# A change to a kernel

A Trainium2 kernel in raw Bass. Each change is traced through the code before it is run; then its result is given, and at the end why.

## The inputs

From the reference program:

~~~python
kernel_name = 'mk_early_fusion_embed_d2_tok_img1024_r4_2883b9'
~~~

The reference program's inputs, by name, type and shape:

~~~text
x: float32 [32, 96, 96, 3]
x_txt: int32 [32, 32]
L0_tok_W_proj: float32 [256, 768]
L0_tok_b_proj: float32 [256]
L0_tok_pos_emb: float32 [36, 256]
L0_txt_weights: float32 [1026, 256]
L0_attn_ln_gamma: float32 [256]
L0_attn_ln_beta: float32 [256]
L0_attn_Wq: float32 [32, 32]
L0_attn_bq: float32 [32]
L0_attn_Wk: float32 [32, 32]
L0_attn_bk: float32 [32]
L0_attn_Wv: float32 [32, 32]
L0_attn_bv: float32 [32]
L0_attn_Wp: float32 [32, 32]
L0_attn_u_bias: float32 [8, 32]
L0_attn_v_bias: float32 [8, 32]
L0_attn_Wo: float32 [256, 256]
L0_attn_bo: float32 [256]
L0_ffn_w1: float32 [1024, 256]
L0_ffn_conv_w: float32 [1024, 1, 3]
L0_ffn_conv_b: float32 [1024]
L0_ffn_w2: float32 [256, 1024]
L1_attn_qkv_w: float32 [48, 256]
L1_attn_qkv_b: float32 [48]
L1_attn_proj_w: float32 [256, 256]
L1_attn_proj_b: float32 [256]
L1_ffn_Wr: float32 [8, 256]
L1_ffn_br: float32 [8]
L1_ffn_W1: float32 [8, 1024, 256]
L1_ffn_b1: float32 [8, 1024]
L1_ffn_W2: float32 [8, 256, 1024]
L1_ffn_b2: float32 [8, 256]
~~~

## The kernel

This version passes the check below. Parts that the changes do not touch are left out, as marked.

~~~python
import numpy as np
import concourse.bass as bass
from concourse import mybir
from contextlib import ExitStack
F32 = mybir.dt.float32
BF16 = mybir.dt.bfloat16
I32 = mybir.dt.int32
U32 = mybir.dt.uint32
ALU = mybir.AluOpType
ACT = mybir.ActivationFunctionType
AX = mybir.AxisListType
RED = bass.bass_isa.ReduceOp
P = 128
B, S_IMG, S_TXT = 32, 36, 32
S = S_IMG + S_TXT
NTOK = B * S
D = 256
C = D // P
TILES = NTOK // P
# ... lines 20 to 41 left out
E = 8
MAX_TILES = (NTOK + E * (P - 1)) // P
DOWN_AFTER = 4
EPS = 1e-5
MAGIC = 1.5 * 2.0 ** 23
# ... lines 47 to 65 left out
def program(nc, a, out):
    ctx = ExitStack()
    with ctx:
        def sb(name, shape, dt=F32):
            return ctx.enter_context(nc.sbuf_tensor(name, shape, dt))
# ... lines 71 to 73 left out
        hT_t = sb("hT", [P, C * NTOK])
        yT_t = sb("yT", [P, C * NTOK])
# ... lines 76 to 130 left out
        r = Region(yT_t, 0, C * NTOK)
        tok_i = r.take([NTXT], I32, TAB)
# ... lines 133 to 148 left out
        var = sb("var", [P, TILES])
        ve = sb("ve", [P, TILES])
        rstd = sb("rstd", [P, TILES])
        amax = sb("amax", [P, TILES])
        qstep = sb("qstep", [P, TILES])
        qinv = sb("qinv", [P, TILES])
        r = Region(tm_t, 0, TILES * D)
        kbd = [r.take([C, HC * S]) for _ in range(DEEP)]
        qu = [r.take([C, S]) for _ in range(DEEP)]
        yst = [r.take([C, S]) for _ in range(DEEP)]
        qv = r.take([C, S])
        ctxn = r.take([H, DH], parts=S)
        ctxT = r.take([C, S])
        r = last_experts()
        pbd = r.take([C, HC * SP1])
        posp = [r.take([C, HC * SP1], parts=S) for _ in range(2)]
        poss = [r.take([C, HC * S], parts=S) for _ in range(2)]
        sx = [r.take([H, S], parts=S) for _ in range(2)]
        pr = [r.take([H, S], parts=S) for _ in range(2)]
        prT = r.take([H, S], parts=S)
        vaug = [r.take([H, DH + 1], parts=S) for _ in range(2)]
        rz = r.take([H], parts=S)
        mx = [r.take([H], parts=S) for _ in range(2)]
        r = Region(moe_w, DIAG_SLOT * WE, (DIAG_SLOT + 1) * WE)
        pe_bd = r.take([C, HC * SP1])
        wp_bd = r.take([P])
        r = last_experts()
        sv = [r.take([FJ, GN]) for _ in range(2)]
        si = r.take([FJ, GN], BF16)
        uu = [r.take([GB, S + 2]) for _ in range(len(UP_BANKS))]
        tt = {j: r.take([GB, S]) for j in range(FJ) if j not in PE_CHUNKS}
        am = [r.take([GN]) for _ in range(2)]
        r = Region(moe_w, DIAG_SLOT * WE, (DIAG_SLOT + 1) * WE)
        diag = r.take([len(PE_CHUNKS), 3, P])
        mr = [r.take([GN]) for _ in range(2)]
        mi = [r.take([GN]) for _ in range(2)]
        fo = [r.take([C, GN]) for _ in range(2)]
        ziT = yT_t[:, 0:NTOK].bitcast(BF16).rearrange("p (c n) -> p c n", c=C)
        rsb = yT_t[:, NTOK:2 * NTOK]
        wqkv = sb("wqkv", [P, C * 3 * HS])
        wqkv_v = wqkv[:, :].rearrange("p (c n) -> p c n", c=C)
        bq1 = sb("bq1", [HS, 1])
        bk1 = sb("bk1", [HS, 1])
        bv1 = sb("bv1", [S, HS])
        pj = sb("pj", [HS, D])
        pjb = sb("pjb", [P, C])
        cmask = sb("cmask", [S, S])
        pj_raw = carve_pj = Region(moe_w, RAW_SLOT * WE, (RAW_SLOT + 1) * WE).take([D, NREP], parts=HS)
        r = Region(tm_t, 0, TILES * D)
        y7 = [r.take([C, GN]) for _ in range(2)]
        q7 = [r.take([GN], parts=HS) for _ in range(2)]
        k7 = [r.take([GN], parts=HS) for _ in range(2)]
        v7 = [r.take([GB, HS], parts=S) for _ in range(2)]
        w7 = [r.take([GB, S], parts=S) for _ in range(2)]
        o7 = [r.take([GN], parts=HS) for _ in range(2)]
        wr = sb("wr", [P, C * E])
        br = sb("br", [P, E])
        lg = sb("lg", [P, TILES * E])
        lgv = lg[:, :].rearrange("p (t e) -> p t e", e=E)
        z3 = hT_t[:, :].rearrange("p (t d) -> p t d", t=TILES)
        r = Region(yT_t, 0, C * NTOK)
        zTs = [r.take([C, 2 * P]) for _ in range(2)]
        oh = r.take([TILES, E])
        ohb = r.take([TILES, E], BF16)
        rt = r.take([TILES, E])
        rcol = r.take([TILES])
        rev = r.take([E])
        thr = r.take([E, TILES])
        cmp_ = r.take([E, TILES])
        cntp = r.take([E])
        cntb = r.take([E], BF16)
        nt = r.take([E])
        tend = r.take([E])
        tst = r.take([E])
        it24 = r.take([MAX_TILES, E])
        te = r.take([MAX_TILES])
        triu = r.take([P], BF16)
# ... lines 226 to 231 stand in the diff
        r = Region(yT_t, 0, C * NTOK)
        xt = [r.take([D]) for _ in range(2)]
        xT = [r.take([D]) for _ in range(2)]
        h1 = r.take([FF])
        hTm = r.take([FJ, P])
        ysb = [r.take([D]) for _ in range(2)]
        b1s = [r.take([FJ]) for _ in range(2)]
        GATH = 6
        fg = z3
        ps = ctx.enter_context(nc.psum_tensor("ps", [P, 8, PSUM_W], F32))
        scr = [nc.dram_tensor(f"shift{i}", [H, S * SP1], F32, kind="Internal").ap() for i in range(2)]
        xs = nc.dram_tensor("sorted_rows", [MAX_TILES * P, D], F32, kind="Internal").ap()
        ys = nc.dram_tensor("sorted_out", [MAX_TILES * P, D], F32, kind="Internal").ap()
        (pool_past, sync_past, ld_emb, ld_txt, ld_ln, ld_at, ld_w12, ld_ff, ld_a1, ld_pj, ld_rt, ld_b2, ld_pe, ld_moe, ld_moe5, ld_moe467,
         consts, iotas, txt_step, posb_ok, emb_mm, emb_out, txt_mm, txt_out,
         ln_staged, ln_tokps, ln_tok, ln_bn, ln_ba, ln_mv, ln_ve, ln_rstd, ln_z, ln_zT, ln_out,
         q_z, q_amax, q_step, q_inv, q_mul, q_diag, q_bps,
         wq_abs, wq_sum, wq_mean, wq_inv, wq_a, wq_b, wq_done, pj_done) = [sem(n) for n in (
             "pool_past sync_past ld_emb ld_txt ld_ln ld_at ld_w12 ld_ff ld_a1 ld_pj ld_rt ld_b2 ld_pe ld_moe ld_moe5 ld_moe467 "
             "consts iotas txt_step posb_ok emb_mm emb_out txt_mm txt_out "
             "ln_staged ln_tokps ln_tok ln_bn ln_ba ln_mv ln_ve ln_rstd ln_z ln_zT ln_out "
             "q_z q_amax q_step q_inv q_mul q_diag q_bps "
             "wq_abs wq_sum wq_mean wq_inv wq_a wq_b wq_done pj_done").split()]
        (at_bias, at_pbps, at_pbd, at_y, at_qkps, at_qkv, at_vps, at_v, at_posps, at_posp, at_cps, at_s, at_mx,
         at_sub, at_p, at_pTps, at_pT, at_ctxps, at_rz, at_ctx, at_ctxTps, at_ctxT, at_wops, at_res, at_ones) = [
             sem(n) for n in (
                 "at_bias at_pbps at_pbd at_y at_qkps at_qkv at_vps at_v at_posps at_posp at_cps at_s at_mx "
                 "at_sub at_p at_pTps at_pT at_ctxps at_rz at_ctx at_ctxTps at_ctxT at_wops at_res at_ones").split()]
        (ff_pad, ff_diag, ff_cv, ff_mm, ff_u, ff_t1, ff_t2, ff_t3, ff_s, ff_am, ff_red, ff_mr, ff_mi, ff_mul, ff_si, ff_ops,
         ff_fo, ff_fo_free, ff_res) = [sem(n) for n in (
             "ff_pad ff_diag ff_cv ff_mm ff_u ff_t1 ff_t2 ff_t3 ff_s ff_am ff_red ff_mr ff_mi ff_mul ff_si ff_ops "
             "ff_fo ff_fo_free ff_res").split()]
        (a1_y, a1_qps, a1_kps, a1_q, a1_k, a1_vps, a1_v, a1_wps, a1_w, a1_ops, a1_o, a1_pps, a1_res) = [
            sem(n) for n in (
                "a1_y a1_qps a1_kps a1_q a1_k a1_vps a1_v a1_wps a1_w a1_ops a1_o a1_pps a1_res").split()]
        (z_kept, rt_c, rt_lgps, rt_lg, rt_step, rt_cntps, rt_pos, rt_te, rt_pps, rt_cb, sc_zero, sc_rows,
         mo_b1, mo_xTps, mo_xT, mo_h1ps, mo_h1a, mo_h1b, mo_hTps, mo_hTa, mo_hTb, mo_yps, mo_y,
         fin_add, fin_out, st_zero) = [
            sem(n) for n in (
                "z_kept rt_c rt_lgps rt_lg rt_step rt_cntps rt_pos rt_te rt_pps rt_cb sc_zero sc_rows "
                "mo_b1 mo_xTps mo_xT mo_h1ps mo_h1a mo_h1b mo_hTps mo_hTa mo_hTb mo_yps mo_y "
                "fin_add fin_out st_zero").split()]
        ld_patch = [sem(f"ld_patch{i}") for i in range(EG)]
        at_out = [sem(f"at_out{i}") for i in range(2)]
        at_in = [sem(f"at_in{i}") for i in range(2)]
        mo_xin = [sem(f"mo_xin{i}") for i in range(2)]
        mo_yout = [sem(f"mo_yout{i}") for i in range(2)]
        fin_in = [sem(f"fin_in{i}") for i in range(GATH)]
        block = ctx.enter_context(nc.Block())
        def tokps(par):
            return ps[:, par, :]
        def zTps(par):
            return ps[:, 2 + par, :]
        def pairs_then_last(e, step, last):
            step(0, 0, 2)
            step(1, 1, 2)
            with e.Fori(1, PAIRS // 2) as i:
                step(2 * i, 0, 2)
                step(2 * i + 1, 1, 2)
            last(PAIRS, 0, 1)
        def on_pe(g, j):
            return g * len(PE_CHUNKS) + sum(c <= j for c in PE_CHUNKS)
        def on_dve(g, j):
            return g * (FJ - len(PE_CHUNKS)) + sum(c <= j for c in range(FJ) if c not in PE_CHUNKS)
        def batches(e, part, order):
            def step(i, q):
                for name, lag in order:
                    b, turn = DEEP * i + q - lag, (DEEP // 2) * i + (q - lag) // 2
                    if not isinstance(b, int) or 0 <= b < B:
                        part[name](b, (q - lag) % DEEP, turn)
            for s in range(2 * DEEP):
                step(s // DEEP, s % DEEP)
            with e.Fori(2, B // DEEP) as i:
                for q in range(DEEP):
                    step(i, q)
            for s in range(B, B + LAG):
                step(s // DEEP, s % DEEP)
        @block.sync
        def _(sp):
            sp.dma_start(wproj, a["w_proj"]).then_inc(ld_emb, 16)
            for g in range(EG):
                sp.dma_start(patches[:, g], a["patches"][:, g]).then_inc(ld_patch[g], 16)
                if g == 0:
                    sp.dma_start(posb, a["pos"]).then_inc(ld_emb, 16)
                    sp.dma_start(bproj[:, :], a["b_proj"]).then_inc(ld_emb, 16)
            sp.dma_start(w1raw, a["w1"]).then_inc(ld_w12, 16)
            sp.dma_start(w2raw, a["w2"]).then_inc(ld_w12, 16)
            for t, n in ((gamma, "gamma"), (beta, "beta")):
                sp.dma_start(t[:, :], a[n]).then_inc(ld_ln, 16)
            for t, n in ((bqu, "u_bias"), (bqv, "v_bias"), (wsum[:, 0:1], "bq"), (bk0, "bk"), (bv0, "bv"),
                         (bo0, "bo"), (wq_bd, "wq"), (wk_bd, "wk"), (wv_bd, "wv"), (wo, "wo")):
                sp.dma_start(t[:, :], a[n]).then_inc(ld_at, 16)
            for t, n in ((convw, "conv_w"), (convb, "conv_b")):
                sp.dma_start(t[:, :], a[n]).then_inc(ld_ff, 16)
            for t, n in ((wqkv, "wqkv"), (bq1, "bq1"), (bk1, "bk1"), (bv1, "bv1"), (pjb, "pjb")):
                sp.dma_start(t[:, :], a[n]).then_inc(ld_a1, 16)
            for t, n in ((wr, "wr"), (br, "br"), (b1, "b1")):
                sp.dma_start(t[:, :], a[n]).then_inc(ld_rt, 16)
            for e in range(W_EARLY):
                sp.dma_start(moe_w[:, e * WE:(e + 1) * WE], a["moe_w"][:, e]).then_inc(ld_moe, 16)
            def scores_back(b, q, turn):
                par = q % 2
                wait(sp, at_s, b - 1)
                sp.sem_inc(sync_past, 1)
                sp.wait_ge(at_out[par], 16 * turn + 16)
                sp.dma_start(poss[par].rearrange("p a (h c) -> p (a h) c", c=S),
                             scr[par][:, S:S + S * S].rearrange("h (i c) -> i h c", c=S)).then_inc(at_in[par], 16)
            def scores_out(b, q, turn):
                par = q % 2
                wait(sp, at_in[par], 16 * turn)
                sp.sem_inc(sync_past, 1)
                sp.wait_ge(at_posp, b + 1)
                sp.dma_start(scr[par].rearrange("h (i c) -> i h c", c=SP1),
                             posp[par].rearrange("p a (h c) -> p (a h) c", c=SP1)).then_inc(at_out[par], 16)
            batches(sp, {"back": scores_back, "out": scores_out}, [("back", 2), ("out", 1)])
# ... lines 347 to 355 stand in the diff
            sp.wait_ge(ff_res, GROUPS)
            for e in (DIAG_SLOT, *range(RAW_SLOT + 1, E)):
                sp.dma_start(moe_w[:, e * WE:(e + 1) * WE], a["moe_w"][:, e]).then_inc(ld_moe467, 16)
            sp.dma_start(b2[:, :], a["b2"]).then_inc(ld_b2, 16)
            def rows_in(i, par):
                wait(sp, mo_xTps, i - 1)
                sp.dma_start(xt[par], xs[bass.ds(i * P, P), :]).then_inc(mo_xin[par], 16)
            def rows_out(i, par):
                sp.wait_ge(mo_y, i + 1)
                sp.dma_start(ys[bass.ds(i * P, P), :], ysb[par]).then_inc(mo_yout[par], 16)
            sp.wait_ge(sc_rows, 16 * TILES)
            rows_in(0, 0)
            rows_in(1, 1)
            with sp.Fori(0, MAX_TILES // 2 - 1) as i:
                for par in range(2):
                    rows_in(2 * i + 2 + par, par)
                    rows_out(2 * i + par, par)
            rows_out(MAX_TILES - 2, 0)
            rows_out(MAX_TILES - 1, 1)
            for t in range(TILES):
                sp.wait_ge(fin_add, t + 1)
                sp.dma_start(out[t * P:(t + 1) * P, :], tm[:, t]).then_inc(fin_out, 16)
            sp.wait_ge(fin_out, 16 * TILES)
        @block.gpsimd
        def _(gp):
            gp.iota(gidx, [[1, NTXT]], base=0, channel_multiplier=0,
                    allow_small_or_imprecise_dtypes=True).then_inc(iotas, 1)
            gp.iota(base.rearrange("p (b s) -> p b s", b=B), [[S_TXT, B], [0, S_TXT]], base=0,
                    channel_multiplier=0, allow_small_or_imprecise_dtypes=True).then_inc(iotas, 1)
            gp.iota(pid[:, :], [[0, 1]], base=0, channel_multiplier=1,
                    allow_small_or_imprecise_dtypes=True).then_inc(iotas, 1)
            gp.memset(ident[:, :], 0.0).then_inc(consts, 1)
            gp.memset(onesf[:, :], 1.0).then_inc(consts, 1)
            gp.memset(neg_half[:, :], -0.5).then_inc(consts, 1)
            gp.memset(hmask[:, :], 1.0).then_inc(consts, 1)
            gp.memset(cmask[:, :], 1.0).then_inc(consts, 1)
            gp.wait_ge(consts, 5)
            gp.affine_select(out=ident[:, :], in_=ident[:, :], compare_op=ALU.not_equal, fill=1.0,
                             base=0, pattern=[[-1, P]], channel_multiplier=1).then_inc(consts, 1)
            gp.affine_select(out=cmask[:, :], in_=cmask[:, :], compare_op=ALU.is_ge, fill=0.0,
                             base=0, pattern=[[1, S]], channel_multiplier=-1).then_inc(consts, 1)
            gp.affine_select(out=hmask[:, :], in_=hmask[:, :], compare_op=ALU.is_ge, fill=0.0,
                             base=0, pattern=[[-DH, HC]], channel_multiplier=1).then_inc(consts, 1)
            gp.wait_ge(consts, 8)
            gp.affine_select(out=hmask[:, :], in_=hmask[:, :], compare_op=ALU.is_ge, fill=0.0,
                             base=DH - 1, pattern=[[DH, HC]], channel_multiplier=-1).then_inc(consts, 1)
            gp.tensor_copy(identb[:, :], ident[:, :]).then_inc(consts, 1)
            def past(gp):
                gp.sem_inc(pool_past, 1)
            def ln_rstd_all(k):
                for part, (lo, hi) in enumerate(PARTS):
                    n = 2 * k + part + 1
                    gp.wait_ge(ln_mv, n)
                    if k == 0:
                        gp.tensor_scalar(ve[:, lo:hi], var[:, lo:hi], 1.0 + EPS, EPS * EPS,
                                         ALU.mult, ALU.add).then_inc(ln_ve, 1)
                    else:
                        gp.tensor_scalar(ve[:, lo:hi], var[:, lo:hi], EPS, None, ALU.add).then_inc(ln_ve, 1)
                    gp.wait_ge(ln_ve, n)
                    gp.tensor_tensor(rstd[:, lo:hi], ve[:, lo:hi], neg_half[:, lo:hi], ALU.pow).then_inc(ln_rstd, 1)
            ln_rstd_all(0)
            for par in range(2):
                gp.memset(vaug[par][:, :, DH:DH + 1], 1.0).then_inc(at_ones, 1)
            def y_slice(b, q, turn):
                wait(gp, at_vps, b - 3)
                gp.tensor_copy(yst[q], yT[:, :, bass.ds(b * S, S)]).then_inc(at_y, 1)
            def weight_sums(b, q, turn):
                if isinstance(b, int) and b == 2:
                    for n in range(2):
                        gp.wait_ge(wq_abs, n + 1)
                        gp.partition_all_reduce(wsum[:, 2 + n:3 + n], w1m[:, n:n + 1], P,
                                                RED.add).then_inc(wq_sum, 1)
            def subtract_max(b, q, turn):
                gp.wait_ge(at_mx, b + 1)
                gp.tensor_tensor(sx[q % 2], sx[q % 2], mx[q % 2].unsqueeze(2).to_broadcast([S, H, S]),
                                 ALU.subtract).then_inc(at_sub, 1)
            gp.wait_ge(ln_out, LN_STEPS)
            batches(gp, {"y": y_slice, "sub": subtract_max, "weights": weight_sums},
                    [("y", 0), ("sub", 3), ("weights", 0)])
            gp.wait_ge(wq_done, 2)
            gp.memset(zeros, 0.0).then_inc(st_zero, 1)
            gp.wait_ge(ld_ff, 32)
            gp.wait_ge(at_pbd, 2)
            for n, j in enumerate(PE_CHUNKS):
                for k in range(3):
                    ins = gp.tensor_scalar(diag[:, n, k], ident[:, :], convw[:, 3 * j + k:3 * j + k + 1], None,
                                           ALU.mult)
            ins.then_inc(ff_diag, 1)
            ln_rstd_all(1)
            def step_diagonal(u, par, n):
                wait(gp, q_bps, u - 1)
                past(gp)
                for m in range(n):
                    ins = gp.tensor_tensor(stage[par][:, m * P:(m + 1) * P], ident[:, :],
                                           qstep[:, bass.ds(2 * u + m, 1)].to_broadcast([P, P]), ALU.mult)
                ins.then_inc(q_diag, 1)
            gp.wait_ge(q_step, 1)
            gp.wait_ge(ln_tokps, 2 * LN_STEPS)
            pairs_then_last(gp, step_diagonal, step_diagonal)
            for u in uu:
                gp.memset(u[:, :, 0:1], 0.0)
                gp.memset(u[:, :, S + 1:S + 2], 0.0).then_inc(ff_pad, 1)
            def quantise(g, par):
                gp.wait_ge(ff_am, g + 1)
                wait(gp, ff_fo, g - 1)
                past(gp)
                gp.partition_all_reduce(mr[par], am[par], P, RED.absmax).then_inc(ff_red, 1)
                gp.wait_ge(ff_red, g + 1)
                past(gp)
                gp.tensor_scalar(mr[par], mr[par], EPS, 1.0 / 127.0, ALU.max, ALU.mult).then_inc(ff_mr, 1)
                if isinstance(g, int) and g == GROUPS - 1:
                    return
                gp.wait_ge(ff_mi, g + 1)
                gp.tensor_tensor(sv[par], sv[par], mi[par].unsqueeze(1).to_broadcast([P, FJ, GN]),
                                 ALU.mult).then_inc(ff_mul, 1)
            def ff_add(g, par):
                gp.wait_ge(ff_fo, g + 1)
                gp.tensor_tensor(hT[:, :, bass.ds(g * GN, GN)], hT[:, :, bass.ds(g * GN, GN)], fo[par],
                                 ALU.add).then_inc(ff_res, 1)
                gp.wait_ge(ff_res, g + 1)
                gp.sem_inc(ff_fo_free, 1)
            gp.sem_inc(ff_fo_free, 2)
            quantise(0, 0)
            def two_groups(i):
                quantise(2 * i + 1, 1)
                ff_add(2 * i, 0)
                quantise(2 * i + 2, 0)
                ff_add(2 * i + 1, 1)
            two_groups(0)
            with gp.Fori(1, GROUPS // 2 - 1) as i:
                two_groups(i)
            quantise(GROUPS - 1, 1)
            ff_add(GROUPS - 2, 0)
            ff_add(GROUPS - 1, 1)
            ln_rstd_all(2)
            ln_rstd_all(3)
            gp.wait_ge(rt_lg, LN_STEPS)
            gp.iota(rev, [[-1, E]], base=E, channel_multiplier=0,
                    allow_small_or_imprecise_dtypes=True).then_inc(rt_c, 1)
            gp.iota(thr, [[0, E], [P, TILES]], base=0, channel_multiplier=0,
                    allow_small_or_imprecise_dtypes=True).then_inc(rt_c, 1)
            gp.iota(it24, [[1, MAX_TILES], [0, E]], base=0, channel_multiplier=0,
                    allow_small_or_imprecise_dtypes=True).then_inc(rt_c, 1)
            gp.memset(onesb, 1.0).then_inc(rt_c, 1)
            gp.wait_ge(rt_c, 4)
            gp.affine_select(out=triu, in_=onesb, compare_op=ALU.is_gt, fill=0.0, base=0,
# ... lines 502 to 508 stand in the diff
            def bias_slice(i, par):
                e = gp.value_load(tei[0:1, bass.ds(i, 1)], min_val=0, max_val=E - 1)
                wait(gp, mo_hTa, i - 1)
                wait(gp, mo_hTb, i - 1)
                past(gp)
                gp.tensor_copy(b1s[par], b1[:, bass.ds(e * FJ, FJ)]).then_inc(mo_b1, 1)
            gp.wait_ge(rt_te, 1)
            bias_slice(0, 0)
            bias_slice(1, 1)
            with gp.Fori(1, MAX_TILES // 2) as i:
# ... lines 519 to 526 stand in the diff
                                      bass.IndirectOffsetOnAxis(ap=posu[:, t:t + 1], axis=0)
                                      ).then_inc(fin_in[t % GATH], 16)
        @block.scalar
        def _(act):
            act.dma_start(tok_i, a["x_txt"]).then_inc(ld_txt, 16)
            act.dma_start(tab, a["table"]).then_inc(ld_emb, 16)
            act.dma_start(wp_bd, a["wp"]).then_inc(ld_pe, 16)
            act.dma_start(pe_bd, a["pe_bd"]).then_inc(ld_pe, 16)
            for m in range(4):
                c, half = m // 2, m % 2
                act.wait_ge(txt_mm, m + 1)
                dst = hT[:, c].rearrange("p (b s) -> p b s", s=S)[:, half * B // 2:(half + 1) * B // 2, S_IMG:S]
                act.activation(dst, ps[:, 4 + m, 0:PSUM_W].rearrange("p (b s) -> p b s", s=S_TXT),
                               ACT.Copy).then_inc(txt_out, 1)
            for c in range(C):
                act.wait_ge(at_pbps, c + 1)
                act.activation(pbd[:, c], ps[:, 4 + c, 0:HC * SP1], ACT.Copy).then_inc(at_pbd, 1)
            def evac_tok(k):
                def step(u, par, n):
                    g = k * LN_STEPS + u
                    act.wait_ge(ln_tokps, g + 1)
                    act.activation(tm_t[:, bass.ds(u * 2 * D, n * D)], tokps(par)[:, 0:n * D],
                                   ACT.Copy).then_inc(ln_tok, 1)
                pairs_then_last(act, step, step)
            def evac_zT(k):
                def step(u, par, n):
                    g = k * LN_STEPS + u
                    act.wait_ge(ln_zT, g + 1)
                    w = n * P
                    if k == 0:
                        for c in range(C):
                            ins = act.activation(yT[:, c, bass.ds(u * 2 * P, w)], zTps(par)[:, c * w:(c + 1) * w],
                                                 ACT.Identity, bias=beta[:, c:c + 1], scale=gamma[:, c:c + 1])
                    elif k == 1:
                        src = zTps(par).bitcast(BF16)[:, 0:C * w].rearrange("p (c n) -> p c n", c=C)
                        act.activation(ziT[:, :, bass.ds(u * 2 * P, w)], src, ACT.Copy)
                        act.wait_ge(q_bps, u + 1)
                        ins = act.activation(rsb[:, bass.ds(u * 2 * P, w)], ps[:, 4 + par, 0:w], ACT.Copy,
                                             scale=w1m[:, 0:1])
                    elif k == 2:
                        src = zTps(par)[:, 0:C * w].rearrange("p (c n) -> p c n", c=C)
                        ins = act.activation(yT[:, :, bass.ds(u * 2 * P, w)], src, ACT.Copy)
                    else:
                        wait(act, rt_lgps, u - 1)
                        src = zTps(par)[:, 0:C * w].rearrange("p (c n) -> p c n", c=C)
                        ins = act.activation(zTs[par][:, :, 0:w], src, ACT.Copy)
                    ins.then_inc(ln_out, 1)
                    if k == 3:
                        act.activation(hT_t[:, bass.ds(u * 2 * D, n * D)], z[par][:, 0:n * D],
                                       ACT.Copy).then_inc(z_kept, 1)
                pairs_then_last(act, step, step)
            act.wait_ge(ld_ln, 32)
            act.wait_ge(emb_out, EG * C)
            evac_tok(0)
            evac_zT(0)
            def exps(b, q, turn):
                act.wait_ge(at_sub, b + 1)
                wait(act, at_pTps, b - 1)
                act.activation(pr[q % 2], sx[q % 2], ACT.Exp, scale=1.0 / D ** 0.5).then_inc(at_p, 1)
            def evac_v(b, q, turn):
                act.wait_ge(at_vps, b + 1)
                wait(act, at_ctxps, b - 1)
                act.activation(vaug[q % 2][:, :, 0:DH], ps[0:S, 1, 0:D].rearrange("p (h d) -> p h d", h=H),
                               ACT.Copy).then_inc(at_v, 1)
            def evac_ctxT(b, q, turn):
                act.wait_ge(at_ctxTps, b + 1)
                wait(act, at_wops, b)
                act.activation(ctxT, ps[:, 0, 0:C * S].rearrange("p (c n) -> p c n", c=C), ACT.Identity,
                               bias=bv0[:, 0:1]).then_inc(at_ctxT, 1)
            def evac_pT(b, q, turn):
                act.wait_ge(at_pTps, b + 1)
                wait(act, at_ctxps, b)
                act.activation(prT.rearrange("p (a h) c -> p a (h c)", a=C), ps[0:S, 6:8, 0:HC * S],
                               ACT.Copy).then_inc(at_pT, 1)
            def evac_pos(b, q, turn):
                act.wait_ge(at_posps, b + 1)
                wait(act, at_out[q % 2], 16 * turn)
                act.activation(posp[q % 2], ps[0:S, 2:4, 0:HC * SP1], ACT.Copy).then_inc(at_posp, 1)
# ... lines 605 to 687 left out
            with act.Fori(1, MAX_TILES // 2 - 1) as i:
                expert_step(2 * i, 0)
                expert_step(2 * i + 1, 1)
            expert_step(MAX_TILES - 2, 0)
            expert_step(MAX_TILES - 1, 1, more=False)
        @block.vector
        def _(dve):
# ... lines 695 to 704 left out
            step(dve.scalar_tensor_tensor(sepv, tokf, 4.0, gidx, ALU.is_equal, ALU.mult))
# ... lines 706 to 708 left out
            step(dve.scalar_tensor_tensor(padv, tokf, 1.0, padv, ALU.is_equal, ALU.mult))
# ... lines 710 to 716 left out
            step(dve.scalar_tensor_tensor(runs, runs, 1.0, runp, ALU.add, ALU.mult))
# ... lines 718 to 733 left out
            def ternary_part(b, q, turn):
# ... lines 735 to 743 left out
                elif b == 2:
                    dve.wait_ge(wq_sum, 2)
                    dve.tensor_scalar(w1m[:, :], wsum[:, 2:4], 1.0 / (D * FF), EPS, ALU.mult,
# ... lines 747 to 749 left out
                elif b == 3:
                    dve.wait_ge(wq_inv, 1)
                    for n, raw in enumerate((w1raw, w2raw)):
                        dve.tensor_scalar(raw, raw, wsum[:, n:n + 1], MAGIC, ALU.mult, ALU.add).then_inc(wq_a, 1)
                elif b in (4, 5):
                    dve.wait_ge(wq_a, n + 1)
                    dve.tensor_scalar(raw, raw, -MAGIC, -1.0, ALU.add, ALU.max).then_inc(wq_b, 1)
# ... lines 757 to 771 left out
            def moments(k, part):
# ... lines 773 to 780 left out
                dve.scalar_tensor_tensor(m[:, 3], m[:, 1], 0.25, m[:, 1], ALU.mult, ALU.mult)
                dve.tensor_scalar(mean[:, lo:hi], m[:, 2], 0.5, None, ALU.mult).then_inc(ln_ba, 1)
                dve.wait_ge(ln_ba, n + 2)
                dve.scalar_tensor_tensor(var[:, lo:hi], m[:, 0], 1.0 / D, m[:, 3], ALU.mult,
# ... lines 785 to 801 left out
            def normalise(k):
                def step(u, par, n):
# ... lines 804 to 807 left out
                    for m in range(n):
                        t = 2 * u + m
                        dst = z[par][:, m * D:(m + 1) * D]
                        ins = dve.tensor_scalar(dst, tm_t[:, bass.ds(t * D, D)], mean[:, bass.ds(t, 1)],
                                                rstd[:, bass.ds(t, 1)], ALU.subtract, ALU.mult)
# ... lines 813 to 830 left out
            def norm_ctx(b, q, turn):
# ... lines 832 to 836 left out
                dve.tensor_tensor(ctxn, c_ps[:, :, 0:DH], rz.unsqueeze(2).to_broadcast([S, H, DH]),
                                  ALU.mult).then_inc(at_ctx, 1)
            def evac_qk(b, q, turn):
# ... lines 840 to 845 left out
                for c in range(C):
                    k_ps = ps[:, 0, (C + c) * S:(C + c + 1) * S]
                    ins = dve.scalar_tensor_tensor(
                        kbd[q][:, c].rearrange("p (h n) -> p h n", h=HC),
                        k_ps.unsqueeze(1).to_broadcast([P, HC, S]), bk0[:, 0:1],
                        hmask[:, :].unsqueeze(2).to_broadcast([P, HC, S]), ALU.add, ALU.mult)
# ... lines 852 to 875 left out
            def z_tiles(i, n):
                for m in range(n):
                    t = 4 * i + m
                    x = tm_t[:, bass.ds(t * D, D)]
                    dve.tensor_scalar(x, x, mean[:, bass.ds(t, 1)], rstd[:, bass.ds(t, 1)],
                                      ALU.subtract, ALU.mult).then_inc(q_z, 1)
# ... lines 882 to 889 left out
            dve.tensor_scalar(qstep[:, :], amax[:, :], EPS, 1.0 / 127.0, ALU.max, ALU.mult).then_inc(q_step, 1)
# ... lines 891 to 893 left out
            def quant_step(u, par, n):
                g = LN_STEPS + u
                for m in range(n):
                    t = 2 * u + m
                    x = tm_t[:, bass.ds(t * D, D)]
                    ins = dve.tensor_scalar(x, x, qinv[:, bass.ds(t, 1)], MAGIC, ALU.mult, ALU.add)
# ... lines 900 to 902 left out
                dve.tensor_scalar(zb[par][:, 0:n * D], tm_t[:, bass.ds(u * 2 * D, n * D)], -MAGIC, None,
# ... lines 904 to 906 left out
            def dequant(g, j):
# ... lines 908 to 913 left out
                dve.tensor_tensor(uu[j % 4][:, :, 1:S + 1], ps[:, UP_BANKS[j % 4], 0:GN].rearrange("p (b s) -> p b s", b=GB),
                                  rsb[:, bass.ds(g * GN, GN)].rearrange("p (b s) -> p b s", b=GB),
                                  ALU.mult).then_inc(ff_u, 1)
            def taps(g, j):
                n = on_dve(g, j)
                dve.wait_ge(ff_t1, n)
                dve.scalar_tensor_tensor(tt[j], uu[j % 4][:, :, 0:S], convw[:, 3 * j:3 * j + 1], tt[j],
                                         ALU.mult, ALU.add).then_inc(ff_t2, 1)
                dve.wait_ge(ff_t2, n)
                dve.scalar_tensor_tensor(tt[j], uu[j % 4][:, :, 2:S + 2], convw[:, 3 * j + 2:3 * j + 3], tt[j],
                                         ALU.mult, ALU.add).then_inc(ff_t3, 1)
# ... lines 925 to 931 left out
            def round_si(g, gpar):
                dve.wait_ge(ff_mul, g + 1)
                wait(dve, ff_ops, g)
                dve.tensor_scalar(si, sv[gpar], MAGIC, -MAGIC, ALU.add, ALU.add).then_inc(ff_si, 1)
            def ff_out(g, gpar):
                dve.wait_ge(ff_ops, g + 1)
                wait(dve, ff_fo_free, g + 1)
                for c in range(C):
                    ins = dve.scalar_tensor_tensor(fo[gpar][:, c], ps[:, 4 + c, 0:GN], w1m[:, 1:2], mr[gpar],
                                                   ALU.mult, ALU.mult)
# ... lines 942 to 980 left out
            dve.tensor_tensor(sv[1], sv[1], mi[1].unsqueeze(1).to_broadcast([P, FJ, GN]),
                              ALU.mult).then_inc(ff_mul, 1)
# ... lines 983 to 996 left out
            pair_in(7, 8)
            pair_stats(7, 8)
            moments(2, 1)
            normalise(2)
            def y_group(g, par):
                dve.tensor_copy(y7[par], yT[:, :, bass.ds(g * GN, GN)]).then_inc(a1_y, 1)
            def evac_v7(g, par):
                dve.wait_ge(a1_vps, g + 1)
                wait(dve, a1_ops, g - 1)
                dve.tensor_tensor(v7[par], ps[0:S, 2, 0:GB * HS].rearrange("p (b d) -> p b d", b=GB),
                                  bv1[:, :].unsqueeze(1).to_broadcast([S, GB, HS]), ALU.add).then_inc(a1_v, 1)
            def mask7(g, par):
                dve.wait_ge(a1_wps, g + 1)
                dve.tensor_tensor(w7[par], ps[0:S, 3, 0:GN].rearrange("p (b n) -> p b n", b=GB),
                                  cmask[:, :].unsqueeze(1).to_broadcast([S, GB, S]), ALU.mult).then_inc(a1_w, 1)
            def add7(g, par):
                dve.wait_ge(a1_pps, g + 1)
                for c in range(C):
                    dst = hT[:, c, bass.ds(g * GN, GN)]
                    ins = dve.scalar_tensor_tensor(dst, ps[:, 5 + c, 0:GN], pjb[:, c:c + 1], dst,
                                                   ALU.add, ALU.add)
                ins.then_inc(a1_res, 1)
            def step7(s, par, more=True):
                mask7(s - 1, 1 - par)
                evac_v7(s, par)
                if more:
                    y_group(s + 1, 1 - par)
                add7(s - 1, 1 - par)
            dve.wait_ge(ln_out, 3 * LN_STEPS)
            y_group(0, 0)
            y_group(1, 1)
            dve.wait_ge(ld_a1, 80)
            evac_v7(0, 0)
            step7(1, 1)
            with dve.Fori(1, GROUPS // 2 - 1) as i:
                for par in range(2):
                    step7(2 * i + par, par)
            step7(GROUPS - 2, 0)
            step7(GROUPS - 1, 1, more=False)
            mask7(GROUPS - 1, 1)
            add7(GROUPS - 1, 1)
            dve.wait_ge(a1_res, GROUPS)
            gather_stats(3)
            dve.wait_ge(ln_staged, 4 * LN_STEPS)
            normalise(3)
            dve.wait_ge(ld_rt, 48)
            dve.wait_ge(rt_lgps, LN_STEPS)
            dve.tensor_tensor(lgv, ps[:, 4, 0:TILES * E].rearrange("p (t e) -> p t e", e=E),
                              br[:, :].unsqueeze(1).to_broadcast([P, TILES, E]), ALU.add).then_inc(rt_lg, LN_STEPS)
            n[0] = 0
            def rstep(ins):
                n[0] += 1
                ins.then_inc(rt_step, 1)
                dve.wait_ge(rt_step, n[0])
            dve.wait_ge(rt_c, 5)
            dve.wait_ge(rt_lg, LN_STEPS)
            rstep(dve.tensor_reduce(rcol, lgv, AX.X, ALU.max))
            rstep(dve.tensor_tensor(rt, lgv, rcol.unsqueeze(2).to_broadcast([P, TILES, E]), ALU.is_equal))
            rstep(dve.tensor_tensor(rt, rt, rev.unsqueeze(1).to_broadcast([P, TILES, E]), ALU.mult))
            rstep(dve.tensor_reduce(rcol, rt, AX.X, ALU.max))
            rstep(dve.tensor_tensor(oh, rev.unsqueeze(1).to_broadcast([P, TILES, E]),
                                    rcol.unsqueeze(2).to_broadcast([P, TILES, E]), ALU.is_equal))
            dve.tensor_copy(ohb, oh)
            rstep(dve.tensor_reduce(cntp, oh.rearrange("p t e -> p e t"), AX.X, ALU.add))
            dve.tensor_copy(cntb, cntp).then_inc(rt_cb, 1)
            dve.wait_ge(rt_cntps, 1)
            rstep(dve.tensor_copy(nt, ps[:, 5, 0:E]))
            rstep(dve.tensor_tensor(cmp_, nt.unsqueeze(2).to_broadcast([P, E, TILES]), thr, ALU.is_gt))
            rstep(dve.tensor_reduce(nt, cmp_, AX.X, ALU.add))
            rstep(dve.tensor_tensor_scan(tend, onesf[:, 0:E], nt, 0.0, ALU.mult, ALU.add))
            rstep(dve.tensor_tensor(tst, tend, nt, ALU.subtract))
            rstep(dve.tensor_scalar(tst, tst, float(P), None, ALU.mult))
            dve.wait_ge(rt_pps, 1)
            rstep(dve.tensor_tensor(rt, ps[:, 6, 0:TILES * E].rearrange("p (t e) -> p t e", e=E),
                                    tst.unsqueeze(1).to_broadcast([P, TILES, E]), ALU.add))
            rstep(dve.tensor_tensor(rt, rt, oh, ALU.mult))
            rstep(dve.tensor_reduce(rcol, rt, AX.X, ALU.add))
# ... lines 1074 to 1079 stand in the diff
                wait(dve, mo_hTps, i)
                dve.tensor_copy(h1[:, PSUM_W:FF], ps[:, 1, :]).then_inc(mo_h1b, 1)
            def relu_b(i, par):
                dve.wait_ge(mo_hTps, i + 1)
                dve.wait_ge(mo_b1, i + 1)
                for j in range(FJ // 2, FJ):
                    ins = dve.tensor_scalar(hTm[:, j], ps[:, 3, (j - FJ // 2) * P:(j - FJ // 2 + 1) * P],
                                            b1s[par][:, j:j + 1], 0.0, ALU.add, ALU.max)
                ins.then_inc(mo_hTb, 1)
            def out_y(i, ii, par):
                e = dve.value_load(tei[0:1, bass.ds(i, 1)], min_val=0, max_val=E - 1)
                dve.wait_ge(mo_yps, i + 1)
                wait(dve, mo_yout[par], 16 * ii)
                dve.tensor_tensor(ysb[par], ps[:, 4 + par, 0:D], b2[:, bass.ds(e * D, D)],
                                  ALU.add).then_inc(mo_y, 1)
            dve.wait_ge(rt_te, 1)
            dve.wait_ge(ld_b2, 16)
            evac_h(0, 0)
            relu_b(0, 0)
            evac_h(1, 1)
            out_y(0, 0, 0)
            relu_b(1, 1)
            def two_tiles(i):
                for par in range(2):
                    s = 2 * i + par
                    evac_h(s, par)
                    out_y(s - 1, i + par - 1, 1 - par)
                    relu_b(s, par)
            two_tiles(1)
            with dve.Fori(2, MAX_TILES // 2) as i:
                two_tiles(i)
            out_y(MAX_TILES - 1, MAX_TILES // 2 - 1, 1)
            for t in range(TILES):
                dve.wait_ge(fin_in[t % GATH], 16 * (t // GATH + 1))
                dve.tensor_tensor(tm[:, t], tm[:, t], fg[:, t], ALU.add).then_inc(fin_add, 1)
        @block.tensor
        def _(pe):
            pe.wait_ge(ld_emb, 64)
            for g in range(EG):
                pe.wait_ge(ld_patch[g], 16)
                for c in range(C):
                    m = g * C + c
                    wait(pe, emb_out, m - 3)
                    for k in range(KP):
                        ins = pe.matmul(ps[:, m % 4, 0:EGN], wproj[:, k, c * P:(c + 1) * P],
                                        patches[:, g, k], start=(k == 0), stop=(k == KP - 1))
                    ins.then_inc(emb_mm, 1)
            pe.wait_ge(txt_step, 11)
            for m in range(4):
                c, half = m // 2, m % 2
                pe.matmul(ps[:, 4 + m, 0:PSUM_W], tab[:, c * P:(c + 1) * P],
                          sepv[:, half * PSUM_W:(half + 1) * PSUM_W], start=True, stop=True).then_inc(txt_mm, 1)
            pe.wait_ge(ld_pe, 32)
            pe.wait_ge(txt_out, 4)
            for c in range(C):
                pe.matmul(ps[:, 4 + c, 0:HC * SP1], wp_bd, pe_bd[:, c], start=True, stop=True).then_inc(at_pbps, 1)
            def to_tokens(k):
                def step(u, par, n):
                    g = k * LN_STEPS + u
                    pe.wait_ge(ln_staged, g + 1)
                    wait(pe, ln_tok, g - 1)
                    for m in range(n):
                        for c in range(C):
                            ins = pe.transpose(tokps(par)[:, m * D + c * P:m * D + (c + 1) * P],
                                               stage[par][:, c * n * P + m * P:c * n * P + (m + 1) * P],
                                               ident[:, :])
                    ins.then_inc(ln_tokps, 1)
                if k != 2:
                    pairs_then_last(pe, step, step)
                else:
                    for u in range(DOWN_AFTER):
                        step(u, u % 2, 2)
                    down(GROUPS - 1)
                    for u in range(DOWN_AFTER, LN_STEPS):
                        step(u, u % 2, 2 if u < PAIRS else 1)
            def to_features(k):
                def step(u, par, n):
# ... lines 1157 to 1395 left out
            def up_e(i, par):
                e = pe.value_load(tei[0:1, bass.ds(i, 1)], min_val=0, max_val=E - 1)
# ... lines 1398 to 1415 left out
            def down_e(i, par):
                e = pe.value_load(tei[0:1, bass.ds(i, 1)], min_val=0, max_val=E - 1)
# ... lines 1418 to 1445 left out
            with pe.Fori(2, MAX_TILES // 2 - 1) as i:
                two_tiles(i)
            s = MAX_TILES - 2
            up_e(s, 0)
            down_e(s - 1, 1)
            rows_T(s + 1, MAX_TILES // 2 - 1, 1)
# ... lines 1452 to 1456 left out
def lay_out(i):
# ... lines 1458 to 1461 left out
    def heads(w):
        m = np.zeros((P, P), w.dtype)
# ... lines 1464 to 1470 left out
    pe = np.zeros((S, D), np.float32)
    pe[:, 0::2] = np.sin(pos * div)
    pe[:, 1::2] = np.cos(pos * div)
    pe_bd = np.zeros((P, C, HC, SP1), np.float32)
# ... lines 1475 to 1517 left out
def kernel(**inputs):
# ... lines 1519 to 1527 left out
    out = nc.dram_tensor("out_rows", (NTOK, D), F32, kind="ExternalOutput").ap()
# ... lines 1529 to 1531 left out
~~~

## The check

Each version is built for the chip and then run in the instruction-level simulator with its race detector on. The run must end, and the outputs must be finite and agree with the reference within bounds. A version can fail by a data race, a semaphore race, a deadlock, NaN or inf, wrong values, a read of memory that it has not written, or a refusal by the build. The simulator fills memory that was never written with NaN and refuses most reads of bytes that still belong to an earlier tile. The race detector takes semaphore waits and drains, with what follows from them, as order. Queue order serves between TensorE's matmuls and transposes, except in the row-tile case below; on another engine it does not order a compute instruction's write after an earlier compute instruction's read, whatever the distance. It also counts as data races, when nothing orders them, two engines on one PSUM bank and 32-partition quadrant, reads included; two matmuls from different row tiles of one tiling mode into one bank and quadrant; and two Pool instructions in which different Q7 cores both read or both write the same 16 partitions, the cores being counted from each operand's start partition. A wait on an engine's compute instruction covers its earlier compute instructions. Most reads of SBUF or PSUM bytes last written under another tensor's name are refused, padding included.

## Change 1, to the kernel above

~~~diff
--- before.py
+++ after.py
@@ -226,6 +226,7 @@
         onesb = r.take([P], BF16)
         posu = sb("posu", [P, TILES], U32)
         tei = sb("tei", [1, MAX_TILES], I32)
+        used = sb("used", [1, 2], I32)
         zeros = Region(moe_w, RAW_SLOT * WE, (RAW_SLOT + 1) * WE).take([MAX_TILES // 3 * D])
         b2 = wi
         b1 = sb("b1", [P, E * FJ])
@@ -347,9 +348,10 @@
             sp.wait_ge(st_zero, 1)
             for n in range(3):
                 k = MAX_TILES // 3 * P
-                sp.dma_start(xs[n * k:(n + 1) * k, :].rearrange("(p t) d -> p (t d)", p=P),
-                             zeros).then_inc(sc_zero, 16)
-            sp.wait_ge(sc_zero, 48)
+                for rows in (xs, ys):
+                    sp.dma_start(rows[n * k:(n + 1) * k, :].rearrange("(p t) d -> p (t d)", p=P),
+                                 zeros).then_inc(sc_zero, 16)
+            sp.wait_ge(sc_zero, 96)
             sp.dma_start(pj_raw, a["pj"]).then_inc(ld_pj, 16)
             sp.wait_ge(pj_done, 1)
             sp.dma_start(moe_w[:, RAW_SLOT * WE:(RAW_SLOT + 1) * WE], a["moe_w"][:, RAW_SLOT]).then_inc(ld_moe5, 16)
@@ -502,7 +504,7 @@
                              pattern=[[1, P]], channel_multiplier=-1).then_inc(rt_c, 1)
             gp.wait_ge(rt_pos, 1)
             gp.wait_ge(z_kept, LN_STEPS)
-            gp.wait_ge(sc_zero, 48)
+            gp.wait_ge(sc_zero, 96)
             for t in range(TILES):
                 gp.indirect_dma_start(xs, bass.IndirectOffsetOnAxis(ap=posu[:, t:t + 1], axis=0),
                                       z3[:, t], None).then_inc(sc_rows, 16)
@@ -519,8 +521,11 @@
                 bias_slice(2 * i, 0)
                 bias_slice(2 * i + 1, 1)
             gp.wait_ge(sc_rows, 16 * TILES)
-            gp.wait_ge(mo_yout[0], 16 * MAX_TILES // 2)
-            gp.wait_ge(mo_yout[1], 16 * MAX_TILES // 2)
+            counts = [gp.value_load(used[0:1, par:par + 1], min_val=8 * (NTOK // P), max_val=8 * MAX_TILES)
+                      for par in range(2)]
+            for par in range(2):
+                gp.wait_ge(mo_yout[par], counts[par])
+            past(gp)
             for t in range(TILES):
                 wait(gp, fin_add, t - GATH + 1)
                 gp.indirect_dma_start(fg[:, t], None, ys,
@@ -1074,6 +1079,10 @@
             dve.tensor_copy(posu[:, :], rcol).then_inc(rt_pos, 1)
             rstep(dve.tensor_tensor(it24, it24, tend.unsqueeze(1).to_broadcast([P, MAX_TILES, E]), ALU.is_ge))
             rstep(dve.tensor_reduce(te, it24, AX.X, ALU.add))
+            for par in range(2):
+                rstep(dve.tensor_scalar(cntp[0:1, par:par + 1], tend[0:1, E - 1:E], 8.0, 8.0 * (1 - par), ALU.mult,
+                                        ALU.add))
+            dve.tensor_scalar(used[:, :], cntp[0:1, 0:2], 8.0 * MAX_TILES, None, ALU.min)
             dve.tensor_scalar(tei[:, :], te[0:1, :], float(E - 1), None, ALU.min).then_inc(rt_te, 1)
             def evac_h(i, par):
                 dve.wait_ge(mo_h1ps, i + 1)
~~~

### Trace

1. The diff, hunk by hunk.
 - Setup adds `used`, a [1, 2] int32 SBUF tensor.
 - Sync: the zeroing loop fills `ys` as well as `xs`, giving six DMAs on `sc_zero`, and its wait goes from 48 to 96.
 - Pool: the wait before the scatter goes from 48 to 96.
 - Pool: the two full waits on `mo_yout` become register waits on values loaded from `used`, followed by `past(gp)`.
 - Vector: two `rstep` writes into `cntp[0:1, 0:2]` from `tend`, then a clamped write of `used`, ahead of the `tei` write that raises `rt_te`.

2. Constants. NTOK = 32*68 = 2176 and TILES = 17. MAX_TILES = (2176 + 8*127)//128 = 3192//128 = 24. Each zeroing block has 8*128 = 1024 rows, three blocks cover 3072 rows, and `zeros` has 8*256 = 2048 columns. The view `(p t) d -> p (t d)` has t = 8, hence 2048 columns, so the shapes match for `ys` as for `xs`. Six DMAs of 16 make 96, and both printed waits name 96. No smaller count is waited on in the printed code.

3. Could `zeros` be overwritten under the new DMAs? `pj_raw` occupies the same slot of `moe_w`, but its load follows `sp.wait_ge(sc_zero, 96)`. The Trainium skill's DMA page states that only the full increment shows that the data has landed. All six complete increments are required, so the source has been read. The same wait on sync stands ahead of every `rows_out`, so zeroing and results in `ys` are ordered.

4. Values in `used`. `nt` holds tiles per expert after the comparison with multiples of 128, and `tend` is its running sum, so T = `tend[E-1]` is the used tile count, from 17 to 24. Parity 0 gets min(8T + 8, 192) and parity 1 gets min(8T, 192).
 - T = 17: 144 and 136. Even tiles 0..16 are nine, needing 144. Odd tiles 1..15 are eight, needing 128, and 136 exceeds that.
 - T = 20: 168 and 160. Ten even tiles need 160, ten odd need 160.
 - T = 23: 192 and 184. Twelve even tiles need 192, eleven odd need 176.
 - T = 24: 192 after the clamp, and 192.
 Each threshold is at least what is needed and at most 12*16 = 192, so it can be reached. The loaded values lie in the declared 136..192.

5. Can a threshold such as 136, not a multiple of 16, pass on partial increments of an earlier DMA? The DMA page warns of two transfers in flight on one semaphore. Here `out_y` runs `wait(dve, mo_yout[par], 16 * ii)` before writing `ysb[par]`, and `rows_out` waits `mo_y` for that write. Thus DMA ii of one parity is not issued before the earlier ii have reached 16*ii. At 136, eight odd-tile DMAs have completed fully, and the extra 8 can only come from the ninth. One ordered chain feeds each semaphore, so the suspicion of a mixed count is closed.

6. Vector ordering. `cntp` was last read by `tensor_copy(cntb, cntp)`. Several later `rstep` waits cover that read before the new write. `tend` was completed under its own `rstep`. Each new `cntp` write is waited on by `rstep`, so `used` reads completed values. `used` has no increment, but the next instruction is `tei`, which increments `rt_te`, and a wait on it covers the earlier instruction. Pool ran `gp.wait_ge(rt_te, 1)` before `bias_slice(0, 0)`, well ahead of the new `value_load`. `used` is written in both elements under its own name before that read.

7. Scratch lifetime. `cntp` lies in `yT_t`, later overlaid by the MoE tiles. By the takes without padding it starts at column 1024+136+68+136+17+8+136+136 = 1661, inside `h1` (from 1024), in its upper half written by Vector from 1536. Vector runs `dve.wait_ge(rt_te, 1)` before `evac_h(0, 0)`, covering the last `cntp` read. The operands are [1, 1] and [1, 2] in SBUF with fp32 immediates, and the int32 output has the form already used for `tei`.

8. Pool neighbours. The two register waits come consecutively and are followed by `past(gp)`, the shape of `bias_slice` (two `wait` calls, `past`, then an engine instruction). The loads precede both waits and depend only on `rt_te`. No cycle forms: Sync and Vector do not need the gathers until their tile loops end, and Pool has issued all `bias_slice` calls before this point.

9. What now overlaps? The gathers write `fg`, which is `z3` on `hT_t`, while tiles T..23 may still run. Printed MoE buffers are in `yT_t`, `moe_w`, `wi` (`b2`), tensors of their own such as `b1` and `tei`, and PSUM. The scatter's reads of `z3` are closed by `gp.wait_ge(sc_rows, 16 * TILES)`. `tm` is touched only by the final adds and stores. Expert code on ACT and TensorE is left out, so its operands cannot be checked; the printed tile declarations give it no buffer on `hT_t`.

10. Does a gather from `ys` race with late `rows_out` writes? With T = 20, Sync writes rows 2560..3071 for tiles 20..23, and these stores may be incomplete at the gate. The gather reads rows in `posu`, built from `tst` plus a rank, hence below T*128 = 2560. The rows are disjoint. The remaining question is whether the indirect read counts as all of `ys`, named whole as its source. A comparison exists in the printed code: 17 scatters name whole `xs` as destination with no wait among them, and DMA queue order is no order by the DMA page. Whole-tensor counting would make these write conflicts, so actual rows appear to decide. Zeroing `ys` also leaves no unwritten byte under a whole-tensor read. This remains the least certain point.

11. Weighing. Counts, value range, single-chain semaphore and scratch reuse all close. The riskiest new access is the gather of `ys` beside the stores of unused tiles, closed by the disjoint rows in `posu` and the parity thresholds. If indirect reads were taken as the whole of `ys`, a data race would be the first failure. The forecast is a pass, with that reservation.

Verdict before the run: it passes the check (chance of passing: 57 in 100).

### Result

The version failed with a semaphore race.

~~~text
SemaphoreRace: Pool (I-829) waits for semaphore $243 mo_yout0 >= 168, which can be met part-way through SP (I-261) (incremented it to 176): on hardware the wait may pass before all of it has landed.
~~~

## Trying a fix

Pool's register wait asks `mo_yout0` for 168. That is 8T + 8 with T = 20 used tiles. Each `rows_out` adds 16, so the ten even tiles 0 to 18 give 160, and SP's eleventh even store, tile 20, carries the count from 160 to 176. The wait asks for 8 of those 16 increments, a partly landed DMA. The changed `cntp` lines cause this: parity 0 misses a multiple of 16 at even T, parity 1, with 8T, at odd T. Step 5 saw the extra 8 but treated it as harmless. The repair supplies 16*ceil(T/2) and 16*floor(T/2). Computing them on Vector, where `tend` lies, keeps Pool's waits as they are. The lower bound must become 128, for eight odd tiles at T = 17.

~~~diff
--- before.py
+++ after.py
@@ -522,5 +522,5 @@
                 bias_slice(2 * i + 1, 1)
             gp.wait_ge(sc_rows, 16 * TILES)
-            counts = [gp.value_load(used[0:1, par:par + 1], min_val=8 * (NTOK // P), max_val=8 * MAX_TILES)
+            counts = [gp.value_load(used[0:1, par:par + 1], min_val=8 * (NTOK // P - 1), max_val=8 * MAX_TILES)
                       for par in range(2)]
             for par in range(2):
@@ -1081,7 +1081,8 @@
             rstep(dve.tensor_reduce(te, it24, AX.X, ALU.add))
             for par in range(2):
-                rstep(dve.tensor_scalar(cntp[0:1, par:par + 1], tend[0:1, E - 1:E], 8.0, 8.0 * (1 - par), ALU.mult,
+                rstep(dve.tensor_scalar(cntp[0:1, par:par + 1], tend[0:1, E - 1:E], 0.5, 0.25 - 0.5 * par, ALU.mult,
                                         ALU.add))
-            dve.tensor_scalar(used[:, :], cntp[0:1, 0:2], 8.0 * MAX_TILES, None, ALU.min)
+            rstep(dve.tensor_scalar(cntp[0:1, 0:2], cntp[0:1, 0:2], MAGIC, -MAGIC, ALU.add, ALU.add))
+            dve.tensor_scalar(used[:, :], cntp[0:1, 0:2], 16.0, None, ALU.mult)
             dve.tensor_scalar(tei[:, :], te[0:1, :], float(E - 1), None, ALU.min).then_inc(rt_te, 1)
             def evac_h(i, par):
~~~

At T = 20 the inputs to rounding are 10.25 and 9.75, so both waits become 160. Odd T gives whole multiples too, and T = 24 gives 192 twice. Tile 20's store is issued only after `out_y` waits for 160, so its uncounted increments follow the counted ones. `MAGIC` rounding has no ties. The remaining risk is a hidden data race between the gathers' source `ys` and late stores, if rows are not told apart; a pass is likelier. Chance of passing: 70 in 100.

The patched version passed the check.

The run confirms that these waits for whole stores, at 20 used tiles, pass the check; it was not run on a chip. One exception belongs to the account of the thresholds above: at T = 24 the clamp made parity 0's threshold 192, a whole count, so that parity missed a multiple of 16 only at T = 18, 20 and 22. The patch cures the fault and keeps the early gathers. It gives up no overlap. The lowered bound was changed along with the thresholds, so no run tested it alone, and 128 arises only if 17 tiles are used. With 20 tiles used, no printed wait on `mo_yout` counts the last stores of tiles 22 and 23.

## Why change 1 failed

The rule that decides the case is in the message and in the Trainium skill's DMA page: wait for multiples of 16, since an intermediate value does not tell which bytes have landed. Before the change, `16 * MAX_TILES // 2` was a full count of all twelve stores of a parity, whatever the routing.

On a chip the failing wait should do no harm (not run): `wait(dve, mo_yout[par], 16 * ii)` holds the eleventh store until the first ten have landed, and the gather reads rows below 2560, none from tile 20. So only the checker objects, and for data safety the repair removes an unneeded partial wait.

The trace in hindsight. Step 5 asked the right question, "Can a threshold such as 136, not a multiple of 16, pass on partial increments of an earlier DMA?", and closed it because no earlier store could be incomplete. It assumed that a partial count is objectionable only when stores overlap. The check lists semaphore races apart from data races. Step 4 had already printed 168 and 136 beside the needed 160 and 128, and accepted them as "at least what is needed" and reachable. Taking 168 modulo 16 gives 8, which shows the fault before any run.

Step 11 repeated the error by counting "the parity thresholds" among the closing lines. The doubt in step 10, a gather counted as the whole of `ys`, did not materialise: the patched version keeps that gather and those stores. The chain argument in step 5 remains sound for the data, and settles the chip question, not the check.

To carry over. When a constant wait on a DMA semaphore becomes a computed one, evaluate it modulo 16 for every value it can take; a threshold inside the increment of a DMA that the waiting engine is not already ordered after is a semaphore race to this checker even where the stores are chained and the data is safe. A whole multiple is not enough alone: increments that the wait does not count must be ordered after the wait or after the increments that it counts, as `wait(dve, mo_yout[par], 16 * ii)` orders them here.
